# A change to a kernel

A Trainium2 kernel in Tile for eight cores. Each change is traced through the code before it is run; then its result is given, and at the end why.

## The inputs

From the reference program:

~~~python
kernel_name = 'mk_decoder_postln_d1_seqx_r4_b5c017'
~~~

The reference program's inputs, by name, type and shape, before any split over the cores:

~~~text
x: bfloat16 [16, 256, 512]
ctx_512: bfloat16 [16, 256, 128]
L0_attn_Wq: bfloat16 [512, 512]
L0_attn_bq: bfloat16 [512]
L0_attn_Wk: bfloat16 [512, 512]
L0_attn_bk: bfloat16 [512]
L0_attn_Wv: bfloat16 [512, 512]
L0_attn_bv: bfloat16 [512]
L0_attn_Wo: bfloat16 [512, 512]
L0_attn_bo: bfloat16 [512]
L0_ffn_w_gate: bfloat16 [2048, 512]
L0_ffn_w_up: bfloat16 [2048, 512]
L0_ffn_w_down: bfloat16 [512, 2048]
~~~

## The kernel

This version passes the check below.

~~~python
import numpy as np
import concourse.bass as bass
import concourse.tile as tile
from concourse import mybir
ALL = ("core_a", "core_b", "hbm")
F32 = mybir.dt.float32
BF = mybir.dt.bfloat16
F16 = mybir.dt.float16
ALU = mybir.AluOpType
ACT = mybir.ActivationFunctionType
AX = mybir.AxisListType
def input_shard_spec():
    return {
        "x": (ALL, None, None),
        "ctx_512": (ALL, None, None),
        "L0_ffn_w_gate": (ALL, None),
        "L0_ffn_w_up": (ALL, None),
        "L0_ffn_w_down": (None, ALL),
    }
def _hadamard(n):
    h = np.array([[1.0]], np.float32)
    while h.shape[0] < n:
        h = np.block([[h, h], [h, -h]])
    return h
def kernel(tc, ins, outs):
    nc = tc.nc
    groups = [list(range(8))]
    from concourse.libnrt import PhysicalAddress, get_dma_mask_from_physical, logical_to_physical_core_id
    def route(logical, node):
        me = logical_to_physical_core_id(logical, node & 1, trn_type="TRN2")
        p0 = logical_to_physical_core_id(logical - logical % 8, node & 1, trn_type="TRN2")
        return me, p0, get_dma_mask_from_physical(me, p0)
    incs = sum(bin(route(r, 0)[2]).count("1") for r in range(1, 8))
    x, ctx = ins["x"], ins["ctx_512"]
    wg, wu, wd = ins["L0_ffn_w_gate"], ins["L0_ffn_w_up"], ins["L0_ffn_w_down"]
    out = outs[0]
    h128 = _hadamard(128)
    h4 = _hadamard(4)
    hr = np.zeros((128, 4, 512), np.float32)
    for a in range(4):
        for m in range(4):
            hr[:, a, m * 128:(m + 1) * 128] = h4[a, m] * h128
    import ml_dtypes
    bfc = np.concatenate([np.eye(128, dtype=np.float32), hr.reshape(128, -1)], axis=1)
    bfc = bfc.astype(ml_dtypes.bfloat16)
    c_bf = nc.inline_tensor(bfc, name="c_bf")
    c_f16 = nc.inline_tensor(np.eye(128, dtype=np.float16), name="c_f16")
    from contextlib import ExitStack
    EPE, EACT, EDVE, EPOOL, ESP = (mybir.EngineType.PE, mybir.EngineType.Activation, mybir.EngineType.DVE,
                                   mybir.EngineType.Pool, mybir.EngineType.SP)
    es = ExitStack()
    cst = es.enter_context(tc.sbuf_pool(name="cst", bufs=1))
    ps = es.enter_context(tc.psum_pool(name="ps", bufs=1))
    slots = {}
    class Hd:
        def __init__(self, pool=None, make=None, t=None):
            self.pool, self.make, self.t = pool, make, t
            self.writers, self.users = [], []
            self.slot = None
    ops = []
    class Op:
        pass
    def op(eng, cost, fn, w=(), r=(), bonus=0.0, urgent=False, bank=None):
        o = Op()
        o.bank = bank
        o.urgent = urgent
        o.eng = eng if isinstance(eng, tuple) else (eng,)
        o.cost, o.fn, o.bonus, o.i = cost, fn, bonus, len(ops)
        o.deps = set()
        for h in r:
            o.deps.update(h.writers)
        o.new = [h for h in w if h.pool is not None and not h.users]
        for h in w:
            if h.pool is not None and h.writers:
                o.deps.add(h.writers[0])
            h.writers.append(o)
        o.uses = {*w, *r}
        for h in o.uses:
            h.users.append(o)
        o.succ = []
        for d in o.deps:
            d.succ.append(o)
        ops.append(o)
        return o
    LAT = 0.13
    LA, LP = 0.0, 12.0
    def run():
        seq, seen = [], set()
        def visit(o):
            if o not in seen:
                seen.add(o)
                for n in o.succ:
                    visit(n)
                seq.append(o)
        for o in ops:
            visit(o)
        for o in seq:
            o.cp = o.cost + max((s.cp + LAT for s in o.succ), default=0.0)
        for o in ops:
            o.prio = o.cp + o.bonus
            o.left = len(o.deps)
            o.ready = 0.0
        left = {}
        for o in ops:
            for h in o.uses:
                left[h] = left.get(h, 0) + 1
        free = {p: [(0.0, k) for k in range(n)] for p, n in slots.items()}
        engt = {}
        bank = {"w": 0.0, "r": 0.0}
        avail = [o for o in ops if o.left == 0]
        order = []
        while avail:
            best, cand = None, {}
            hold = {h.pool for o in avail if o.urgent and o.ready <= max(engt.values()) for h in o.new}
            for o in avail:
                if o.urgent:
                    if all(len(free[p]) >= sum(h.pool == p for h in o.new) for p in free) and o.ready <= max(engt.values()):
                        best = (None, o, o.ready)
                        break
                    continue
                t = max([o.ready] + [engt.get(e, 0.0) for e in o.eng])
                if o.bank:
                    t = max(t, bank["wr"[o.bank == "w"]])
                if any(h.pool in hold for h in o.new):
                    continue
                need = {}
                ok = True
                for h in o.new:
                    k = need.get(h.pool, 0)
                    fl = sorted(free[h.pool])
                    if k >= len(fl):
                        ok = False
                        break
                    t = max(t, fl[k][0])
                    need[h.pool] = k + 1
                if ok:
                    cand.setdefault(o.eng[0], []).append((t, o))
            if best is None and cand:
                pick = []
                for e, c in cand.items():
                    tm = min(t for t, _ in c) + 0.2
                    p1 = max((o.prio, -t, -o.i, o, t) for t, o in c if t <= tm)
                    c2 = [(o.prio, -t, -o.i, o, t) for t, o in c if t < p1[4] + min(p1[3].cost, LA) and o.prio > p1[0] + LP]
                    pick.append(max(c2) if c2 else p1)
                best = min(((t, -p, -i, o, t) for p, _, i, o, t in pick))[2:]
            if best is None:
                for o in avail:
                    if o.urgent and all(len(free[p]) >= sum(h.pool == p for h in o.new) for p in free):
                        best = (None, o, o.ready)
            if best is None:
                for o in avail:
                    print("STUCK", o.eng, o.fn.__name__, o.fn.__code__.co_firstlineno, [(h.pool) for h in o.new])
                for p in free:
                    if not free[p]: print("EMPTY", p)
            assert best is not None, "no slot"
            _, o, t = best
            avail.remove(o)
            for h in o.new:
                free[h.pool].sort()
                _, h.slot = free[h.pool].pop(0)
            end = t + o.cost
            for e in o.eng:
                engt[e] = engt.get(e, 0.0) + o.cost if o.urgent else end
            o.t0 = t
            if o.bank:
                bank[o.bank] = max(bank[o.bank], end + 0.16)
            order.append(o)
            for h in o.uses:
                left[h] -= 1
                if left[h] == 0 and h.pool is not None:
                    free[h.pool].append((max(u.t0 + u.cost for u in h.users) + LAT, h.slot))
            for s in o.succ:
                s.left -= 1
                s.ready = max(s.ready, end + (0.0 if s.eng == o.eng == ("PE",) else 0.06 if s.eng == o.eng else 0.16 if o.eng == ("PE",) else LAT))
                if s.left == 0:
                    avail.append(s)
        place()
        for h in placed:
            if not h.writers: continue
            w = h.writers[0]
            print("PRED", h.nm, w.eng[0], round(w.t0, 2), round(h.writers[-1].t0 + h.writers[-1].cost, 2))
        for o in order:
            for h in o.new:
                h.t = h.make(h.slot)
            o.fn()
        return max(o.t0 + o.cost for o in ops)
    def psum(kind, dt=F32, shape=(128, 512)):
        return Hd(kind, lambda k: ps.tile(list(shape), dt, tag=f"{kind}{k}", name=f"{kind}{k}"))
    slots["mm"] = 7
    slots["pv"] = 3
    slots["dp"] = 1
    pvt = []
    def third(k):
        if not pvt:
            pvt.append(ps.tile([128, 3, 8, 17], F32, tag="pv0", name="pv0"))
        return pvt[0][:, k]
    dyn = es.enter_context(tc.sbuf_pool(name="dyn", bufs=1))
    placed = []
    def nbytes(shape, dt):
        n = int(np.prod(shape[1:])) * (4 if dt == F32 else 2)
        return (n + 31) // 32 * 32
    def sb(tag, n, shape, dt=BF):
        slots[tag] = n
        h = Hd(tag, None)
        h.shape, h.dt, h.nm = list(shape), dt, f"{tag}_{len(placed)}"
        h.off = None
        placed.append(h)
        return h
    top = [0]
    def early(shape, dt, name):
        h = sb(name, 1, shape, dt)
        h.pool = None
        h.off = top[0]
        top[0] += nbytes(shape, dt)
        h.t = dyn.tile(h.shape, dt, name=name, offset=h.off)
        return h
    def place():
        done = []
        for h in placed:
            h.a = -1.0 if h.off is not None else min(u.t0 for u in h.users)
            h.z = max(u.t0 + u.cost for u in h.users) + 0.3
        for h in sorted(placed, key=lambda h: h.a):
            if h.off is None:
                n = nbytes(h.shape, h.dt)
                off = 0
                for q in sorted((q for q in done if q.z > h.a), key=lambda q: q.off):
                    if q.off - off >= n:
                        break
                    off = max(off, q.off + nbytes(q.shape, q.dt))
                h.off = off
                h.make = lambda k, h=h: dyn.tile(h.shape, h.dt, name=h.nm, offset=h.off)
            done.append(h)
        print("bytes", max(h.off + nbytes(h.shape, h.dt) for h in placed))
    def keep(shape, dt, name, pool=cst):
        return Hd(t=pool.tile(list(shape), dt, name=name))
    uid = [0]
    def small(shape=(128, 2), dt=F32):
        uid[0] += 1
        return keep(shape, dt, f"sm{uid[0]}")
    def d(n, mode=1.0, o=0.07):
        return n * 1.04e-3 / mode + o
    def a(n, o=0.07):
        return n * 0.833e-3 + o
    erl = cst
    xT = [early([128, 4, 256], BF, f"xT{i}") for i in range(2)]
    wT = {nm: early([128, 4, 512], BF, "t" + nm) for nm in ("Wq", "Wk", "Wv", "Wo")}
    ctxT = cst.tile([128, 512], BF, name="ctxT")
    raw = early([128, 3072], BF, "raw")
    bias = cst.tile([128, 4], BF, name="bias")
    brow = cst.tile([128, 2, 512], BF, name="brow")
    ident = keep([128, 128], BF, "ident")
    bof = cst.tile([128, 512], BF, name="bof")
    xnh = early([128, 4, 512], BF, "xn")
    xn = xnh.t
    ctn = cst.tile([128, 2, 2, 128], BF, name="ctn")
    kex = keep([128, 4, 8, 512], BF, "kex")
    hrt = keep([128, 4, 512], BF, "hrt")
    idf16 = keep([128, 128], F16, "idf16")
    kscr = nc.dram_tensor("kscr", [4, 2, 16, 512], BF)
    rv_ = raw.t
    sy = nc.sync
    with tc.manual_schedule(engines={EPOOL, ESP, EACT, EDVE}):
        sy.dma_start_transpose(xT[0].t[:], x[0, :, :])
        sy.dma_start_transpose(wT["Wk"].t[:], ins["L0_attn_Wk"][:, :])
        sy.dma_start_transpose(wT["Wv"].t[:], ins["L0_attn_Wv"][:, :])
        sy.dma_start_transpose(wT["Wq"].t[:], ins["L0_attn_Wq"][:, :])
        sy.dma_start_transpose(ctxT[:], ctx[:, :, :].rearrange("b t c -> (b t) c"))
        sy.dma_start(out=xn[:, 0:2, :], in_=x[0, :, :].rearrange("(s p) d -> p s d", p=128))
        sy.dma_start_transpose(xT[1].t[:], x[1, :, :])
        sy.dma_start_transpose(wT["Wo"].t[:], ins["L0_attn_Wo"][:, :])
        tbl = cst.tile([1, 2], F32, name="tbl")
        nc.vector.memset(tbl[:], 0.0)
        nc.scalar.activation(tbl[:, 1:2], tbl[:, 0:1], ACT.Exp)
        kz = kex.t[:].rearrange("p a b c -> p (a b c)").bitcast(mybir.dt.uint32)
        onesb = keep([128, 512], BF, "onesb")
        U32 = mybir.dt.uint32
        bz = brow[:].rearrange("p a f -> p (a f)").bitcast(U32)
        nc.vector.memset(onesb.t[:].bitcast(U32), 0x3F803F80)
        nc.vector.memset(bz, 0)
        nc.vector.memset(bz[32:64, :], 0x3D003D00)
        nc.vector.memset(kz[:, 0:2880], 0)
        kzf = kex.t[:].rearrange("p a b c -> p (a b c)").bitcast(F32)
        zero = cst.tile([128, 1], F32, name="zero")
        g = nc.gpsimd
        g.memset(zero[:], 0.0)
        nc.scalar.activation(kzf[:, 2880:5120], zero[:].to_broadcast([128, 2240]), ACT.Copy)
        for i, nm in enumerate(("bq", "bk")):
            g.dma_start(out=brow[0:1, i, :], in_=ins["L0_attn_" + nm][:].unsqueeze(0))
        g.dma_start(out=bias[:], in_=ins["L0_attn_bv"][:].rearrange("(t p) -> p t", p=128))
        g.dma_start(out=bof[:], in_=ins["L0_attn_bo"][:].unsqueeze(0).to_broadcast([128, 512]))
        g.memset(kz[:, 5120:8192], 0)
        vaug = keep([128, 2, 2, 8, 17], BF, "vaug")
        g.memset(vaug.t[:], 1.0)
        g.dma_start(out=kscr[:, :, :, :].rearrange("f j d t -> (f j d) t"), in_=ctxT[:])
        g.dma_start(out=ident.t[:], in_=c_bf[:, 0:128])
        sy.dma_start(out=ctn[:], in_=ctx[:, :, :].rearrange("b (t p) c -> p b t c", p=128))
        for j in range(4, 8):
            sy.dma_start(out=kex.t[16 * j:16 * j + 16, :, j, :], in_=kscr[:, j // 4, :, :].rearrange("f d t -> d f t"))
        sy.dma_start_transpose(rv_[:, 0:1024].rearrange("p (k i) -> p k i", k=4), wg[:, :])
        sy.dma_start_transpose(rv_[:, 1024:2048].rearrange("p (k i) -> p k i", k=4), wu[:, :])
        sy.dma_start_transpose(rv_[:, 2048:3072].rearrange("p (k i) -> p k i", k=2), wd[:, :])
        sy.dma_start(out=xn[:, 2:4, :], in_=x[1, :, :].rearrange("(s p) d -> p s d", p=128))
        sy.dma_start(out=hrt.t[:].rearrange("p a f -> p (a f)"), in_=c_bf[:, 128:])
        sy.dma_start(out=idf16.t[:], in_=c_f16[:])
    def ext(t, *hs):
        op("X%d" % len(ops), t, lambda: None, w=hs)
    op("ACT", 5.0, lambda: None, bonus=500)
    op("POOL", 9.5, lambda: None, bonus=500)
    ext(4.0, xT[0])
    ext(5.3, wT["Wk"])
    ext(7.5, wT["Wv"])
    ext(9.6, wT["Wq"])
    ext(15.0, wT["Wo"])
    ext(12.6, xT[1])
    ext(19.3, raw)
    kscrh = Hd()
    ext(12.5, kscrh)
    ext(25.0, hrt, idf16)
    ext(5.5, ident)
    vec, act, pe, gp = nc.vector, nc.scalar, nc.tensor, nc.gpsimd
    biasf = keep([128, 4], F32, "biasf")
    neg1 = keep([128, 1], F32, "neg1")
    nhalf = keep([128, 4], F32, "nhalf")
    ones = keep([128, 128], F32, "ones")
    def consts():
        vec.memset(nhalf.t[:], -0.5)
        vec.memset(neg1.t[:], -1.0)
        vec.memset(ones.t[:], 1.0)
    op("DVE", 4.7, consts, w=[nhalf, neg1, ones], bonus=500)
    def biases():
        vec.tensor_copy(biasf.t[:], bias[:])
    bh = Hd(t=bias)
    ext(4.5, bh)
    op("DVE", 0.1, biases, w=[biasf], r=[bh], bonus=500)
    ctnh = Hd(t=ctn)
    xnb = [Hd(), Hd()]
    ext(12.0, xnb[0])
    ext(16.5, ctnh)
    ext(23.0, xnb[1])
    xb = [sb("xb", 2, [128, 2, 512], F32) for b in range(2)]
    for b in range(2):
        for q in range(2):
            op("POOL", 1.1, lambda b=b, q=q: gp.tensor_tensor(xb[b].t[:, q, :], xn[:, 2 * b + q, :], bof[:], op=ALU.add), w=[xb[b]], r=[xnb[b], xnh], bonus=500 if b == 0 else 0)
        if b == 0:
            op("POOL", 0.6, lambda: gp.tensor_copy(vaug.t[:, :, :, :, 0:16].rearrange("p b t k d -> p (b t) k d"), ctn[:].rearrange("p b t (k d) -> p (b t) k d", d=16)), w=[vaug], r=[ctnh], bonus=20)
    def kexdma():
        for j in range(4):
            gp.dma_start(out=kex.t[16 * j:16 * j + 16, :, j, :], in_=kscr[:, j // 4, :, :].rearrange("f d t -> d f t"))
    kd = Hd()
    op("POOL", 2.2, kexdma, w=[kd], r=[kscrh], bonus=490)
    op("XK", 2.0, lambda: None, w=[kex], r=[kd])
    ksq = sb("ksq", 1, [128, 512], F32)
    op("ACT", 0.55, lambda: act.activation(ksq.t[:], ctn[:].rearrange("p b t c -> p (b t c)"), ACT.Square), w=[ksq], r=[ctnh], bonus=-40)
    kn = keep([128, 33], F32, "kn")
    def guard1():
        vec.tensor_reduce(out=kn.t[:, 0:32], in_=ksq.t[:].rearrange("p (g d) -> p g d", d=16), axis=AX.X, op=ALU.add)
        vec.tensor_reduce(out=kn.t[:, 32:33], in_=kn.t[:, 0:32], axis=AX.X, op=ALU.max)
        vec.tensor_scalar(kn.t[:, 32:33], kn.t[:, 32:33], 190.0, None, op0=ALU.is_gt)
    op("DVE", 0.95, guard1, w=[kn], r=[ksq], bonus=45)
    gps = psum("mm")
    op("PE", 0.1, lambda: pe.matmul(gps.t[0:1, 0:1], lhsT=ones.t[:, 0:1], rhs=kn.t[:, 32:33], start=True, stop=True), w=[gps], r=[kn, ones], bonus=62)
    gi = keep([1, 1], mybir.dt.int32, "gi")
    op("DVE", 0.1, lambda: vec.tensor_copy(gi.t[:], gps.t[0:1, 0:1]), w=[gi], r=[gps], bonus=62)
    flag = keep([1, 1], F32, "flagh")
    fl = []
    def loadflag():
        fl.append(nc.values_load(gi.t[0:1, 0:1], min_val=0, max_val=128))
    op(("PE", "ACT", "DVE", "POOL"), 0.15, loadflag, w=[flag], r=[gi], urgent=True)
    def layernorm(ys, outs_, tgt, bonus=0.0):
        for i, (yh, yv) in enumerate(ys):
            mv, st, rs_ = small((128, 2)), small((128, 6)), small((128, 1))
            op("DVE", 0.61, lambda st=st, yv=yv: vec.bn_stats(st.t[:], yv()), w=[st], r=[yh], bonus=bonus)
            def agg(st=st, mv=mv):
                vec.bn_aggr(mv.t[:], st.t[:])
                vec.tensor_scalar(mv.t[:, 1:2], mv.t[:, 1:2], 1e-5, None, op0=ALU.add)
            op("DVE", 0.22, agg, w=[mv], r=[st], bonus=bonus)
            op("POOL", 0.66, lambda mv=mv, rs_=rs_: gp.tensor_tensor(rs_.t[:], mv.t[:, 1:2], nhalf.t[:, 0:1], op=ALU.pow), w=[rs_], r=[mv, nhalf], bonus=bonus)
            op("DVE", 0.46, lambda i=i, yv=yv, mv=mv, rs_=rs_: vec.tensor_scalar(outs_[i](), yv(), mv.t[:, 0:1], rs_.t[:, 0:1], op0=ALU.subtract, op1=ALU.mult), w=[tgt[i]], r=[yh, rs_, mv], bonus=bonus)
    x1 = [keep([128, 2, 512], BF, f"x1_{b}") for b in range(2)]
    x1h = [[Hd(), Hd()] for b in range(2)]
    x1T = [keep([128, 4, 256], BF, f"x1T{b}") for b in range(2)]
    x1Th = [[Hd(), Hd()] for b in range(2)]
    y2 = [keep([128, 512], F32, f"y2_{u}") for u in range(4)]
    B_LIN, B_ATT, B_PRE, B_GATE, B_TAIL = (70.0, 35.0), (40.0, 30.0, 20.0, 10.0), (35.0, 33.0, 28.0, 25.0), (10.0, 8.0, 4.0, 2.0), (9.0, 6.0, 3.0, 0.0)
    def transposes(sh, src, dh, dst, evac, bonus):
        tp = psum("mm", BF, (128, 4, 128))
        def tr():
            for k in range(4):
                pe.transpose(tp.t[:, k, :], src(k), ident.t[:])
        op("PE", 0.27, tr, w=[tp], r=[sh, ident], bonus=bonus)
        if evac == "ACT":
            op("ACT", a(512), lambda: act.copy(dst(), tp.t[:]), w=[dh], r=[tp], bonus=bonus)
        else:
            op("DVE", d(512, 2), lambda: vec.tensor_copy(dst(), tp.t[:]), w=[dh], r=[tp], bonus=bonus)
    def warm():
        wp = ps.tile([128, 512], F32, tag="mm6", name="mm6")
        for _ in range(9):
            pe.matmul(wp[:], lhsT=onesb.t[:, 0:128], rhs=onesb.t[:], start=True, stop=True)
    op("PE", 3.9, warm, r=[onesb], bonus=500)
    def linattn(b):
        bo_ = B_LIN[b]
        cT = sb("cT", 2, [128, 4, 256])
        def proj(nm, ft):
            pp = psum("mm", F32, (128, 256))
            def f():
                for k in range(4):
                    pe.matmul(pp.t[:], lhsT=wT[nm].t[:, k, ft * 128:(ft + 1) * 128], rhs=xT[b].t[:, k, :], start=(k == 0), stop=(k == 3 and nm == "Wv"))
                if nm != "Wv":
                    pe.matmul(pp.t[:], lhsT=brow[:, int(nm == "Wk"), ft * 128:(ft + 1) * 128], rhs=onesb.t[:, 0:256], start=False, stop=True)
            op("PE", (0.54 if nm == "Wv" else 0.66), f, w=[pp], r=[wT[nm], xT[b], bh, onesb], bonus=bo_)
            return pp
        for ft in range(4):
            ph = {}
            for i, nm in ((1, "Wk"), (0, "Wq")):
                pp = proj(nm, ft)
                e = sb("e", 3, [128, 256])
                op("ACT", 0.36, lambda e=e, pp=pp: act.activation(e.t[:], pp.t[:], ACT.Exp, bias=neg1.t[:, 0:1]), w=[e], r=[pp, neg1], bonus=bo_)
                p_ = ph[nm] = sb("ph" + nm, 8, [128, 256])
                op("DVE", 0.34, lambda p_=p_, pp=pp, e=e: vec.scalar_tensor_tensor(p_.t[:], e.t[:], 1.0, pp.t[:], op0=ALU.min, op1=ALU.max), w=[p_], r=[pp, e], bonus=bo_)
            pv = proj("Wv", ft)
            kv = sb("kv", 4, [128, 256])
            if b == 0:
                va = sb("va", 2, [128, 256])
                op("ACT", 0.36, lambda va=va, pv=pv, ft=ft: act.activation(va.t[:], pv.t[:], ACT.Identity, bias=biasf.t[:, ft:ft + 1]), w=[va], r=[pv, biasf], bonus=bo_)
                op("DVE", 0.2, lambda kv=kv, va=va, k_=ph["Wk"]: vec.tensor_tensor(kv.t[:], va.t[:], k_.t[:], op=ALU.mult), w=[kv], r=[va, ph["Wk"]], bonus=bo_)
            else:
              op("DVE", 0.40, lambda kv=kv, pv=pv, k_=ph["Wk"], ft=ft: vec.scalar_tensor_tensor(kv.t[:], pv.t[:], biasf.t[:, ft:ft + 1], k_.t[:], op0=ALU.add, op1=ALU.mult), w=[kv], r=[pv, ph["Wk"], biasf], bonus=bo_)
            cu = sb("cu", 4, [128, 256])
            op("DVE", 0.58, lambda kv=kv, cu=cu: vec.tensor_tensor_scan(cu.t[:], onesb.t[:, 0:256], kv.t[:], 0.0, op0=ALU.mult, op1=ALU.add), w=[cu], r=[kv, onesb], bonus=bo_)
            op("DVE", 0.20, lambda cu=cu, q_=ph["Wq"], ft=ft: vec.tensor_tensor(cT.t[:, ft, :], q_.t[:], cu.t[:], op=ALU.mult), w=[cT], r=[cu, ph["Wq"]], bonus=bo_)
        ys = []
        for s in range(2):
            o_ = psum("mm")
            def wo(s=s, o_=o_):
                for k in range(4):
                    pe.matmul(o_.t[:], lhsT=cT.t[:, k, s * 128:(s + 1) * 128], rhs=wT["Wo"].t[:, k, :], start=(k == 0), stop=(k == 3))
            op("PE", 1.055, wo, w=[o_], r=[cT, wT["Wo"]], bonus=bo_)
            y = sb("y", 3, [128, 512], F32)
            op("DVE", 0.61, lambda y=y, o_=o_, s=s: vec.scalar_tensor_tensor(y.t[:], o_.t[:], 32.0 ** -0.5, xb[b].t[:, s, :], op0=ALU.mult, op1=ALU.add), w=[y], r=[o_, xb[b]], bonus=bo_)
            ys.append((y, lambda y=y: y.t[:]))
        layernorm(ys, [lambda s=s: x1[b].t[:, s, :] for s in range(2)], x1h[b], bo_)
        for s in range(2):
            transposes(x1h[b][s], lambda k, s=s: x1[b].t[:, s, k * 128:(k + 1) * 128], x1Th[b][s], lambda s=s: x1T[b].t[:, :, s * 128:(s + 1) * 128], "DVE", bo_)
    exps = []
    chain, chain2, attn = Hd(), Hd(), Hd()
    G = {nm: keep(sh, dt, nm) for nm, sh, dt in (("gP", [128, 2, 256], BF), ("gT", [128, 2, 2, 128], BF), ("gqf", [128, 128], BF), ("gkf", [128, 8, 256], BF), ("gm", [128, 2], F32), ("gat", [128, 2, 16], F32))}
    PVB = 10
    def attention(u):
        b, s = u // 2, u % 2
        bo_ = B_ATT[u]
        ts = slice(s * 128, (s + 1) * 128)
        for ft in range(4):
            po = Hd("pv", third)
            for pr in range(2):
                kvh = 2 * ft + pr
                ex = [sb("ex", 12, [128, 4, 128]) for _ in range(2)]
                for tt in range(2):
                    sc = psum("mm", F32, (128, 4, 128))
                    def scf(sc=sc, tt=tt, ft=ft, pr=pr):
                        for h in range(4):
                            pe.matmul(sc.t[:, h, :], lhsT=kex.t[:, ft, 4 * pr + h, b * 256 + tt * 128:b * 256 + tt * 128 + 128],
                                      rhs=x1T[b].t[:, ft, ts], start=True, stop=True)
                    op("PE", 0.265, scf, w=[sc, chain], r=[kex, x1Th[b][s], chain], bonus=bo_ + 3)
                    exps.append(op("ACT", a(512), lambda e=ex[tt], sc=sc: act.activation(e.t[:], sc.t[:], ACT.Exp, scale=0.25), w=[ex[tt]], r=[sc], bonus=bo_))
                def pv(ex=ex, po=po, kvh=kvh, pr=pr):
                    for h in range(4):
                        for tt in range(2):
                            pe.matmul(po.t[:, 4 * pr + h, :], lhsT=ex[tt].t[:, h, :], rhs=vaug.t[:, b, tt, kvh, :], start=(tt == 0), stop=(tt == 1))
                op("PE", 0.19, pv, w=[po, chain2], r=[*ex, vaug, chain2], bonus=bo_ + PVB, bank="w")
            fs = slice(ft * 128, ft * 128 + 128)
            rc = small((128, 8))
            op("DVE", 0.13, lambda po=po, rc=rc: vec.reciprocal(rc.t[:], po.t[:, :, 16]), w=[rc], r=[po], bonus=bo_ + PVB, bank="r")
            at = sb("at", 3, [128, 8, 16], F32)
            op("DVE", 0.21, lambda po=po, rc=rc, at=at: vec.tensor_tensor(at.t[:], po.t[:, :, 0:16], rc.t[:].unsqueeze(2).to_broadcast([128, 8, 16]), op=ALU.mult), w=[at], r=[rc, po], bonus=bo_ + PVB, bank="r")
            op("DVE", 0.21, lambda at=at, fs=fs: vec.tensor_tensor(y2[u].t[:, fs], at.t[:].rearrange("p h d -> p (h d)"), x1[b].t[:, s, fs], op=ALU.add), w=[y2[u], attn], r=[at, x1h[b][s]], bonus=bo_ + PVB)
        gs, gt, gq = psum("mm", F32, (128, 2, 256)), psum("mm", BF, (128, 2, 2, 128)), psum("mm", F32, (128, 2, 17))
        gP, gT, gqf, gkf, gm, gat = (G[k] for k in ("gP", "gT", "gqf", "gkf", "gm", "gat"))
        def fallback():
            with tc.If(fl[0] > 0):
                with tc.For_i(0, 4, 1) as ft:
                    vec.tensor_copy(gqf.t[:], x1T[b].t[:, bass.ds(ft, 1), ts].rearrange("p a f -> p (a f)"))
                    vec.tensor_copy(gkf.t[:], kex.t[:, bass.ds(ft, 1), :, b * 256:b * 256 + 256].rearrange("p a v f -> p (a v) f"))
                    for r in range(4):
                        for v in range(2):
                            pe.matmul(gs.t[:, v, :], lhsT=gqf.t[:], rhs=gkf.t[:, 2 * r + v, :], start=True, stop=True)
                        vec.tensor_reduce(out=gm.t[:], in_=gs.t[:], axis=AX.X, op=ALU.max)
                        vec.tensor_scalar(gm.t[:], gm.t[:], -0.25, None, op0=ALU.mult)
                        for v in range(2):
                            act.activation(gP.t[:, v, :], gs.t[:, v, :], ACT.Exp, scale=0.25, bias=gm.t[:, v:v + 1])
                        for v in range(2):
                            for tt in range(2):
                                pe.transpose(gt.t[:, v, tt, :], gP.t[:, v, tt * 128:(tt + 1) * 128], ident.t[:])
                        vec.tensor_copy(gT.t[:], gt.t[:])
                        for v in range(2):
                            for tt in range(2):
                                pe.matmul(gq.t[:, v, :], lhsT=gT.t[:, v, tt, :], rhs=vaug.t[:, b, tt, bass.ds(2 * ft + r // 2, 1), :], start=(tt == 0), stop=(tt == 1))
                        vec.reciprocal(gm.t[:], gq.t[:, :, 16])
                        vec.tensor_tensor(gat.t[:], gq.t[:, :, 0:16], gm.t[:].unsqueeze(2).to_broadcast([128, 2, 16]), op=ALU.mult)
                        c0 = ft * 128 + r * 32
                        vec.tensor_tensor(y2[u].t[:, bass.ds(c0, 32)], gat.t[:].rearrange("p h d -> p (h d)"), x1[b].t[:, s, bass.ds(c0, 32)], op=ALU.add)
        op(("PE", "ACT", "DVE", "POOL"), 0.2, fallback, w=[y2[u], gs, gt, gq], r=[flag, y2[u], kex, vaug, x1Th[b][s], x1h[b][s], ident], bonus=bo_, urgent=True)
    mine = keep([128, 3072], BF, "mine")
    wall = [keep([128, 8, 2048], BF, "wallA"), keep([128, 8, 1024], BF, "wallB")]
    ws = keep([128, 4], F32, "ws")
    wsh = keep([128, 2], F32, "wsh")
    def weights():
        B_ = 60.0
        wsum = keep([128, 3], F32, "wsum")
        for i in range(3):
            op("ACT", a(1024) + 0.1, lambda i=i: act.activation(mine.t[:, i * 1024:(i + 1) * 1024], raw.t[:, i * 1024:(i + 1) * 1024], ACT.Abs, accum_out=wsum.t[:, i:i + 1]), w=[wsum, mine], r=[raw], bonus=B_)
        sps = psum("mm")
        op("PE", 0.1, lambda: pe.matmul(sps.t[0:2, 0:3], lhsT=ones.t[:, 0:2], rhs=wsum.t[:], start=True, stop=True), w=[sps], r=[wsum, ones], bonus=B_)
        smine = keep([2, 4], F32, "smine")
        def cp():
            vec.memset(smine.t[:], 0.0)
            vec.tensor_copy(smine.t[:, 0:3], sps.t[0:2, 0:3])
        op("DVE", 0.2, cp, w=[smine], r=[sps], bonus=B_)
        sall = keep([2, 8, 4], F32, "sall")
        def bc0():
            with tc.collective(replica_groups=groups, shared_outs=[sall.t[:]], sems=1) as cc:
                (rs,) = cc.sems
                cc.remote_dma_broadcast_einops(sall.t[:], smine.t[:], remote_sem=rs, repeat="R p f -> S p R f")
                cc.wait_inc(rs, 16, acquire=[sall.t[:]])
        s_ = Hd()
        op("POOL", 0.5, bc0, w=[s_], r=[smine], bonus=B_)
        op("XS", 4.0, lambda: None, w=[sall], r=[s_], bonus=B_)
        bps = psum("mm")
        op("PE", 0.1, lambda: pe.matmul(bps.t[:, 0:32], lhsT=ones.t[0:1, :], rhs=sall.t[0:1, :, :].rearrange("p r f -> p (r f)"), start=True, stop=True), w=[bps], r=[sall], bonus=B_)
        ws4 = keep([128, 4], F32, "ws4")
        wsi = keep([128, 4], F32, "wsi")
        def sc_():
            vec.tensor_reduce(out=ws4.t[:], in_=bps.t[:, 0:32].rearrange("p (r f) -> p f r", r=8), axis=AX.X, op=ALU.add)
            vec.tensor_scalar(ws.t[:], ws4.t[:], 1.0 / (2048 * 512), 1e-5, op0=ALU.mult, op1=ALU.max)
            vec.reciprocal(wsi.t[:], ws.t[:])
            vec.tensor_scalar(wsh.t[:, 0:1], ws.t[:, 0:1], 0.5, None, op0=ALU.mult)
            vec.tensor_scalar(wsh.t[:, 1:2], ws.t[:, 1:2], wsh.t[:, 0:1], None, op0=ALU.mult)
        op("DVE", 0.55, sc_, w=[ws, wsi], r=[bps], bonus=B_)
        q_ = [Hd(), Hd()]
        for i in range(3):
            def qf(i=i):
                sl = slice(i * 1024, (i + 1) * 1024)
                vec.tensor_scalar(mine.t[:, sl], raw.t[:, sl], wsi.t[:, i:i + 1], 192.0, op0=ALU.mult, op1=ALU.add)
                vec.tensor_scalar(mine.t[:, sl], mine.t[:, sl], 193.0, 191.0, op0=ALU.min, op1=ALU.max)
                vec.tensor_scalar(mine.t[:, sl], mine.t[:, sl], -192.0, None, op0=ALU.add)
            op("DVE", 1.25, qf, w=[q_[i // 2]], r=[wsi, raw, mine], bonus=B_ - 5 * (i // 2))
        wcc = []
        def bc1(i, lo, hi):
            if i == 0:
                wcc.append(tc.collective(replica_groups=groups, shared_outs=[wall[0].t[:], wall[1].t[:]], sems=2))
                wcc.append(wcc[0].__enter__())
            cc = wcc[1]
            cc.remote_dma_broadcast_einops(wall[i].t[:], mine.t[:, lo:hi], remote_sem=cc.sems[i], repeat="R p f -> S p R f")
            if i == 1:
                for k in range(2):
                    cc.wait_inc(cc.sems[k], 16, acquire=[wall[k].t[:]])
                wcc[0].__exit__(None, None, None)
        w_ = [Hd(), Hd()]
        x0 = Hd()
        op("POOL", 0.5, lambda: bc1(0, 0, 2048), w=[w_[0]], r=[q_[0]], bonus=B_)
        op("XW0", 12.5, lambda: None, w=[x0], r=[w_[0]], bonus=B_)
        op("XW2", 0.1, lambda: None, w=[wall[0]], r=[x0, w_[1]], bonus=B_)
        op("POOL", 0.5, lambda: bc1(1, 2048, 3072), w=[w_[1]], r=[q_[1], w_[0]], bonus=B_)
        op("XW1", 18.5, lambda: None, w=[wall[1]], r=[w_[1]], bonus=B_ - 30)
    fin = [keep([128, 512], BF, f"fin{t}") for t in range(4)]
    ov = out[:, :, :].rearrange("(r b) (s p) d -> r (b s) p d", r=8, p=128)
    oall = cst.tile([128, 4, 8, 512], BF, name="oall")
    box = {}
    def emit(t):
        if not box:
            box["cc"] = es.enter_context(tc.collective(replica_groups=groups, shared_outs=[oall[:]], sems=4))
        cc = box["cc"]
        first = not box.get("f")
        box["f"] = True
        for arm in tc.SwitchCoreId([EPOOL, ESP], n=256):
            rank = arm.logical % 8
            if rank == 0:
                nc.sync.dma_start(out=ov[0, t, :, :], in_=fin[t].t[:])
                if first:
                    cc.wait_entry_barrier(synchronizes=[oall[:]])
                cc.wait_inc(cc.sems[t], incs, acquire=[oall[:, t, :, :]])
                nc.sync.dma_start(out=ov[1:8, t, :, :].rearrange("r p d -> p r d"), in_=oall[:, t, 1:8, :])
            else:
                me, p0, m = route(arm.logical, arm.node_id_4)
                assert me == arm.pa.phys
                pa = PhysicalAddress.from_phys(p0, node_id=arm.node_id_4)
                cc.remote_dma(oall[:, t, rank, :], fin[t].t[:], remote_sem=cc.sems[t], pid=pa.pnc, routing_id=pa.rid, dma_engine_mask=m)
    IST = ("POOL", "POOL", "POOL", None)
    TANH = (True, False, False, False)
    def ffn(u):
        b = u // 2
        bo_ = B_PRE[u]
        x2, x2T, xqT = sb("x2", 4, [128, 512]), sb("x2T", 2, [128, 4, 128]), sb("xqT", 3, [128, 4, 128])
        layernorm([(y2[u], lambda: y2[u].t[:])], [lambda: x2.t[:]], [x2], bo_)
        xh1, xh = sb("xh1", 2, [128, 2, 2, 128]), sb("xh", 2, [128, 2, 2, 128])
        def h4x():
            xa = x2.t[:].rearrange("p (a f) -> p a f", a=2)
            h1 = xh1.t[:].rearrange("p a b f -> p a (b f)")
            vec.tensor_tensor(h1[:, 0], xa[:, 0], xa[:, 1], op=ALU.add)
            vec.tensor_tensor(h1[:, 1], xa[:, 0], xa[:, 1], op=ALU.subtract)
            vec.tensor_tensor(xh.t[:, :, 0], xh1.t[:, :, 0], xh1.t[:, :, 1], op=ALU.add)
            vec.tensor_tensor(xh.t[:, :, 1], xh1.t[:, :, 0], xh1.t[:, :, 1], op=ALU.subtract)
        op("DVE", 0.95, h4x, w=[xh1, xh], r=[x2], bonus=bo_)
        transposes(xh, lambda k: xh.t[:, k // 2, k % 2, :], x2T, lambda: x2T.t[:], ("DVE", "ACT")[b], bo_)
        hp = psum("mm")
        pam, pac, pri, pdq = small((128, 1)), small((128, 1)), small((128, 1)), small((128, 1))
        def hf():
            for k in range(4):
                pe.matmul(hp.t[:, k * 128:(k + 1) * 128], lhsT=x2T.t[:, k, :], rhs=hrt.t[:, 0, 0:128], start=True, stop=True)
        op("PE", 0.265, hf, w=[hp], r=[x2T, hrt], bonus=bo_)
        op("DVE", 0.6, lambda: vec.tensor_reduce(out=pam.t[:], in_=hp.t[:], axis=AX.X, op=ALU.max, apply_absolute_value=True), w=[pam], r=[hp], bonus=bo_)
        def smf():
            vec.tensor_scalar(pac.t[:], pam.t[:], 1e-5 * 512 ** 0.5, 1.0 / 127.0, op0=ALU.max, op1=ALU.mult)
            vec.reciprocal(pri.t[:], pac.t[:])
            vec.tensor_scalar(pdq.t[:], pac.t[:], 512 ** -0.5, None, op0=ALU.mult)
        op("DVE", 0.35, smf, w=[pac, pri, pdq], r=[pam], bonus=bo_)
        q16 = sb("q16", 2, [128, 512], F16)
        if b == 0:
            op("DVE", d(512) + 0.05, lambda: vec.tensor_scalar(q16.t[:], hp.t[:], pri.t[:, 0:1], 1536.0, op0=ALU.mult, op1=ALU.add), w=[q16], r=[hp, pri], bonus=bo_)
        else:
            op("ACT", a(512) + 0.1, lambda: act.activation(q16.t[:], hp.t[:], ACT.Copy, bias=1536.0, scale=pri.t[:]), w=[q16], r=[hp, pri], bonus=bo_)
        xq = sb("xq", 2, [128, 512])
        op("DVE", 0.28, lambda: vec.tensor_scalar(xq.t[:], q16.t[:], -1536.0, pdq.t[:, 0:1], op0=ALU.add, op1=ALU.mult), w=[xq], r=[q16, pdq], bonus=bo_)
        transposes(xq, lambda k: xq.t[:, k * 128:(k + 1) * 128], xqT, lambda: xqT.t[:], ("DVE", "ACT")[b], bo_)
        bo_ = B_GATE[u]
        cur = []
        for r in (0, 2, 1, 3):
            pair = [psum("mm", F32, (128, 2, 2, 128)) for _ in range(2)]
            for off in (0, 1024):
                gq_ = pair[off // 1024]
                def gf(gq_=gq_, off=off, r=r):
                    for v in range(2):
                        for i in range(2):
                            for k in range(4):
                                pe.matmul(gq_.t[:, v, i, :], lhsT=wall[0].t[:, r + 4 * v, off + k * 256 + i * 128:off + k * 256 + i * 128 + 128], rhs=xqT.t[:, k, :], start=(k == 0), stop=(k == 3))
                op("PE", 1.055, gf, w=pair if off == 0 else [gq_], r=[xqT, wall[0]], bonus=bo_)
            sg = sb("sg", 3, [128, 2, 2, 128])
            hT = sb("hT", 14, [128, 2, 2, 128])
            if TANH[u]:
                th = sg
                tanhs.append(op("ACT", a(512, 0.16), lambda th=th, g_=pair[0]: act.activation(th.t[:], g_.t[:], ACT.Tanh, scale=wsh.t[:, 0:1]), w=[th], r=[pair[0], ws], bonus=bo_))
                gt_ = sb("gt", 2, [128, 2, 2, 128])
                op("DVE", d(512) + 0.05, lambda gt_=gt_, th=th, g_=pair[0]: vec.scalar_tensor_tensor(gt_.t[:], th.t[:], 1.0, g_.t[:], op0=ALU.add, op1=ALU.mult), w=[gt_], r=[th, pair[0]], bonus=bo_)
                ug = sb("ug", 2, [128, 2, 2, 128])
                op("ACT", a(512, 0.16), lambda ug=ug, u_=pair[1]: act.activation(ug.t[:], u_.t[:], ACT.Copy, scale=wsh.t[:, 1:2]), w=[ug], r=[pair[1], ws], bonus=bo_)
                op("DVE", d(512, 2), lambda hT=hT, ug=ug, gt_=gt_: vec.tensor_tensor(hT.t[:], ug.t[:], gt_.t[:], op=ALU.mult), w=[hT], r=[ug, gt_], bonus=bo_)
            else:
                si = op("ACT", a(512, 0.16), lambda sg=sg, g_=pair[0]: act.activation(sg.t[:], g_.t[:], ACT.Silu, scale=ws.t[:, 0:1]), w=[sg], r=[pair[0], ws], bonus=bo_)
                silus.append(si)
                ug = sb("ug", 2, [128, 2, 2, 128])
                op("ACT", a(512, 0.16), lambda ug=ug, u_=pair[1]: act.activation(ug.t[:], u_.t[:], ACT.Copy, scale=ws.t[:, 1:2]), w=[ug], r=[pair[1], ws], bonus=bo_)
                op("DVE", d(512, 2), lambda hT=hT, ug=ug, sg=sg: vec.tensor_tensor(hT.t[:], ug.t[:], sg.t[:], op=ALU.mult), w=[hT], r=[ug, sg], bonus=bo_)
            if IST[u]:
                hi = sb("hT", 14, [128, 2, 2, 128])
                en = gp if IST[u] == "POOL" else vec
                def bi(hi=hi, hT=hT, en=en):
                    en.tensor_tensor(hi.t[:, :, 0], hT.t[:, :, 0], hT.t[:, :, 1], op=ALU.add)
                    en.tensor_tensor(hi.t[:, :, 1], hT.t[:, :, 0], hT.t[:, :, 1], op=ALU.subtract)
                op(IST[u], 1.2 if IST[u] == "POOL" else 2 * d(256, 2), bi, w=[hi], r=[hT], bonus=bo_)
                hT = hi
            h4 = sb("hT", 14, [128, 2, 2, 128])
            def b4(h4=h4, hT=hT):
                vec.tensor_tensor(h4.t[:, 0], hT.t[:, 0], hT.t[:, 1], op=ALU.add)
                vec.tensor_tensor(h4.t[:, 1], hT.t[:, 0], hT.t[:, 1], op=ALU.subtract)
            op("DVE", 2 * d(256, 2), b4, w=[h4], r=[hT], bonus=bo_)
            cur.append(h4)
        for last, pairs in ((False, ((0, 1), (2, 3))), (True, ((0, 2), (1, 3)))):
            nxt = [None] * 4
            for i0, i1 in pairs:
                lo, hi = cur[i0], cur[i1]
                n2 = [sb("hf", 8, [128, 2, 2, 128]) if last else sb("hT", 14, [128, 2, 2, 128]) for _ in range(2)]
                def bf(n2=n2, lo=lo, hi=hi):
                    vec.tensor_tensor(n2[0].t[:], lo.t[:], hi.t[:], op=ALU.add)
                    vec.tensor_tensor(n2[1].t[:], lo.t[:], hi.t[:], op=ALU.subtract)
                op("DVE", 2 * d(512, 2), bf, w=n2, r=[lo, hi], bonus=bo_)
                nxt[i0], nxt[i1] = n2
            cur = nxt
        hcur = {r: (cur[(0, 2, 1, 3)[r % 4]], r // 4) for r in range(8)}
        bs = B_TAIL[u]
        t = u
        if True:
            am2, ac, ri, dq = small((128, 4)), small((128, 1)), small((128, 1)), small((128, 1))
            yp = [psum("mm", F32, (128, 2, 256)) for _ in range(4)]
            for half in range(4):
                def hm(half=half, yp=yp):
                    for j in range(2):
                        for k in range(2):
                            hh, v = hcur[2 * half + j]
                            if IST[u]:
                                pe.matmul(yp[half].t[:, j, k * 128:(k + 1) * 128], lhsT=hh.t[:, v, k, :], rhs=hrt.t[:, 0, 0:128], start=True, stop=True)
                                continue
                            pe.matmul(yp[half].t[:, j, :], lhsT=hh.t[:, v, k, :], rhs=hrt.t[:, k, 0:256], start=(k == 0), stop=(k == 1))
                op("PE", 0.265 if IST[u] else 0.527, hm, w=yp if half == 0 else [yp[half]], r=[hcur[2 * half + j][0] for j in range(2)] + [hrt], bonus=bs)
                op("DVE", d(512), lambda half=half, yp=yp, am2=am2: vec.tensor_reduce(out=am2.t[:, half:half + 1], in_=yp[half].t[:].rearrange("p a b -> p (a b)"), axis=AX.X, op=ALU.max, apply_absolute_value=True), w=[am2], r=[yp[half]], bonus=bs)
            def sm1(am2=am2, ac=ac, ri=ri):
                vec.tensor_reduce(out=ac.t[:], in_=am2.t[:], axis=AX.X, op=ALU.max)
                vec.tensor_scalar(ac.t[:], ac.t[:], 1e-5 * 2048 ** 0.5, 1.0 / 127.0, op0=ALU.max, op1=ALU.mult)
                vec.reciprocal(ri.t[:], ac.t[:])
            op("DVE", 0.3, sm1, w=[ac, ri], r=[am2], bonus=bs)
            op("DVE", 0.1, lambda ac=ac, dq=dq: vec.tensor_scalar(dq.t[:], ac.t[:], ws.t[:, 2:3], 2048 ** -0.5, op0=ALU.mult, op1=ALU.mult), w=[dq], r=[ac, ws], bonus=bs)
            hqT = []
            for half in range(2):
                hq = sb("hq", 8, [128, 1024], F16)
                for q in range(2):
                    if t == 3 and half == 1:
                        op("DVE", d(512) + 0.06, lambda hq=hq, half=half, yp=yp, ri=ri, q=q: vec.tensor_scalar(hq.t[:, q * 512:(q + 1) * 512], yp[2 * half + q].t[:].rearrange("p a b -> p (a b)"), ri.t[:, 0:1], 1536.0, op0=ALU.mult, op1=ALU.add), w=[hq], r=[yp[2 * half + q], ri], bonus=bs)
                        continue
                    op("ACT", a(512) + 0.1, lambda hq=hq, half=half, yp=yp, ri=ri, q=q: act.activation(hq.t[:, q * 512:(q + 1) * 512], yp[2 * half + q].t[:].rearrange("p a b -> p (a b)"), ACT.Copy, bias=1536.0, scale=ri.t[:]), w=[hq], r=[yp[2 * half + q], ri], bonus=bs)
                tp = psum("mm", F16, (128, 8, 128))
                def tq(tp=tp, hq=hq):
                    for j in range(8):
                        pe.transpose(tp.t[:, j, :], hq.t[:, j * 128:(j + 1) * 128], idf16.t[:])
                op("PE", 0.53, tq, w=[tp], r=[hq, idf16], bonus=bs)
                hT_ = sb("hqT", 8, [128, 8, 128])
                if t < 2 or (t == 3 and half == 0):
                    op("ACT", a(1024), lambda hT_=hT_, tp=tp: act.activation(hT_.t[:], tp.t[:], ACT.Copy, bias=-1536.0), w=[hT_], r=[tp], bonus=bs)
                else:
                    op("DVE", d(1024, 2), lambda hT_=hT_, tp=tp: vec.tensor_scalar(hT_.t[:], tp.t[:], -1536.0, None, op0=ALU.add), w=[hT_], r=[tp], bonus=bs)
                hqT.append(hT_)
            dp = Hd("dp", lambda k: ps.tile([128, 512], F32, tag="pv0", name="pv0")) if u % 2 == 0 else psum("mm")
            dch = Hd()
            for half in range(4):
                def df(half=half, dp=dp, hqT=hqT):
                    for j in range(4):
                        a_ = 4 * half + j
                        pe.matmul(dp.t[:], lhsT=hqT[half // 2].t[:, a_ % 8, :], rhs=wall[1].t[:, a_ // 2, (a_ % 2) * 512:(a_ % 2 + 1) * 512], start=(a_ == 0), stop=(a_ == 15))
                op("PE", 1.05, df, w=[dp, dch], r=[hqT[half // 2], wall[1], dch, attn], bonus=bs)
            y3 = sb("y", 3, [128, 512], F32)
            op("DVE", 0.62, lambda y3=y3, dp=dp, dq=dq: vec.scalar_tensor_tensor(y3.t[:], dp.t[:], dq.t[:], x2.t[:], op0=ALU.mult, op1=ALU.add), w=[y3], r=[dp, dq, x2], bonus=bs)
            layernorm([(y3, lambda y3=y3: y3.t[:])], [lambda t=t: fin[t].t[:]], [fin[t]], bs)
            op("POOL", 1.0, lambda t=t: emit(t), r=[fin[t]], bonus=bs)
    silus, tanhs = [], []
    linattn(0)
    weights()
    linattn(1)
    for u in range(4):
        attention(u)
    for u in range(4):
        ffn(u)
    table = keep([1, 2], F32, "table")
    def silu_table():
        act.activation(table.t[:, 1:2], tbl[:, 0:1], ACT.Silu)
    tb = op("ACT", 1.5, silu_table, w=[table], bonus=60)
    for e in exps + tanhs:
        tb.deps.add(e)
        e.succ.append(tb)
    for si in silus:
        si.deps.add(tb)
        tb.succ.append(si)
    with tc.manual_schedule(engines={EPE, EACT, EDVE, EPOOL}):
        total = run()
    print("scheduled", total)
    es.close()
~~~

## The check

Each version is built for the chip and then run in the instruction-level simulator with its race detector on. The run must end, and the outputs must be finite and agree with the reference within bounds. A version can fail by a data race, a semaphore race, a deadlock, NaN or inf, wrong values, a read of memory that it has not written, or a refusal by the build. The simulator fills memory that was never written with NaN and refuses most reads of bytes that still belong to an earlier tile. Tile gives a tile its slot at its first write; tiles of one tag take their slots in the order in which the code first writes them, while other ready work may be reordered; a deadlock over slots is found when the kernel is built.

## Change 1, to the kernel above

~~~diff
--- before.py
+++ after.py
@@ -372,9 +372,8 @@
             op("DVE", 0.61, lambda st=st, yv=yv: vec.bn_stats(st.t[:], yv()), w=[st], r=[yh], bonus=bonus)
             def agg(st=st, mv=mv):
                 vec.bn_aggr(mv.t[:], st.t[:])
-                vec.tensor_scalar(mv.t[:, 1:2], mv.t[:, 1:2], 1e-5, None, op0=ALU.add)
-            op("DVE", 0.22, agg, w=[mv], r=[st], bonus=bonus)
-            op("POOL", 0.66, lambda mv=mv, rs_=rs_: gp.tensor_tensor(rs_.t[:], mv.t[:, 1:2], nhalf.t[:, 0:1], op=ALU.pow), w=[rs_], r=[mv, nhalf], bonus=bonus)
+            op("DVE", 0.13, agg, w=[mv], r=[st], bonus=bonus)
+            op("POOL", 0.66, lambda mv=mv, rs_=rs_: gp.tensor_scalar(rs_.t[:], mv.t[:, 1:2], 1e-5, -0.5, op0=ALU.add, op1=ALU.pow), w=[rs_], r=[mv], bonus=bonus)
             op("DVE", 0.46, lambda i=i, yv=yv, mv=mv, rs_=rs_: vec.tensor_scalar(outs_[i](), yv(), mv.t[:, 0:1], rs_.t[:, 0:1], op0=ALU.subtract, op1=ALU.mult), w=[tgt[i]], r=[yh, rs_, mv], bonus=bonus)
     x1 = [keep([128, 2, 512], BF, f"x1_{b}") for b in range(2)]
     x1h = [[Hd(), Hd()] for b in range(2)]
~~~

### Trace

1. The diff has one hunk, inside `layernorm`.
   - `agg` loses the DVE `tensor_scalar` that adds 1e-5 to `mv[:, 1:2]`, and its modelled cost goes from 0.22 to 0.13.
   - The Pool op changes from `gp.tensor_tensor(... nhalf ... pow)` to `gp.tensor_scalar(rs_, mv[:, 1:2], 1e-5, -0.5, op0=add, op1=pow)`, and `nhalf` leaves its read list.
   - Buffers touched are `mv` [128,2], `rs_` [128,1] and `nhalf` [128,4], all F32 in SBUF. No PSUM bank, explicit semaphore or pool tag is named.

2. Arithmetic. `bn_stats` fills `st` [128,6], and `bn_aggr` fills `mv` with the mean in column 0 and the variance in column 1. Before, DVE stored var+1e-5 and Pool raised it to `nhalf`, which `vec.memset(nhalf.t[:], -0.5)` sets. Now op0 gives var+1e-5 and op1 gives (var+1e-5)^-0.5. Are the immediates in the right order? The call is positional: input, first scalar, second scalar. The kernel's own `vec.tensor_scalar(mine.t[:, sl], raw.t[:, sl], wsi.t[:, i:i + 1], 192.0, op0=ALU.mult, op1=ALU.add)` has the same layout, so 1e-5 goes with add and -0.5 with pow. The base is positive even at zero variance, so no NaN or inf arises there.

3. Does anything else read column 1 expecting epsilon to be present? The final normalisation takes `mv.t[:, 0:1]` and `rs_.t[:, 0:1]` only. `mv` is allocated separately for each call by `small`. First trip: `linattn(0)`, i=0, target `x1[0][:, 0, :]`. Middle trip: the layernorm in `ffn(1)` into `x2`. Last trip: `ffn(3)` on `y3` into `fin[3]`. All three read `rs_` from the new op, so the value is equal apart from rounding.

4. Writers and ordering. `mv` is written by `bn_aggr` on DVE, read by Pool for the variance and by DVE for the mean. The scheduler edge is `w=[rs_], r=[mv]`, with `agg` in `mv.writers`, so emission places `agg` first. Tile then sees a read after write on `mv` and makes the semaphore. The removed `tensor_scalar` was an in-place DVE access to `mv`; its removal leaves one writer instead of two, and no hand-written wait belonged to it. The DVE neighbour after `bn_aggr` may be any ready op; its dependencies remain tracked by access.

5. Operand legality. Pool must not touch PSUM: `mv` and `rs_` come from `small`, which uses `keep` in `cst`, an SBUF pool. Both operands are F32, [128,1], starting at partition 0; the column-1 address is 4 bytes in, which is element-aligned. Both scalars are immediates, and the Trainium skill says an immediate on the Vector engine is fp32. Is pow accepted in a Pool `tensor_scalar`? The preceding version issued pow on Pool through `tensor_tensor`, so the engine evaluates that ALU op on two tensors; the Trainium skill does not say which ALU ops Pool's `tensor_scalar` form takes. This point remains as a residual refusal risk, with no printed line against it.

6. `nhalf` left without a reader. It still sits in `w=[nhalf, neg1, ones]` of `consts`, so `h.users` is nonempty, and it has `pool=None`, so nothing returns to `free`. It is not in `placed`, so `place()` ignores it. A written but unread 16-byte-per-partition tile takes space as before.

7. Schedule effects. `run()` orders everything from costs, so 0.09 less per `agg` shifts critical paths and start times, and may reorder emission. Could slots run out ("no slot")? Pools `mm` (7), `pv` (3) and `dp` (1) are handed out only if free, and multi-slot claims such as `w=yp if half == 0` take all slots at once. Pool-lifetime dependencies are unchanged, and the edge set loses only `nhalf`. A tiny time shift could alter who claims a slot first, but nothing printed points to a cycle.

8. Space. `place()` picks `off` from predicted lifetimes, so offsets may move. Persistent `cst` tiles are unchanged in count and size. The peak of `dyn` cannot be formed without running the schedule, and no tile grew. A wrongly predicted lifetime only makes overlapping tiles, whose reuse Tile orders from their accesses.

9. Collectives. `bc0`, `bc1` and `emit` keep their data chains: `bc1(1)` reads `w_[0]`, and `emit(t)` reads `fin[t]`. Every core builds the same order, so the `cc.wait_inc` counts of 16 and `incs` are untouched. Layernorm ops on Pool between the two `bc1` calls were already allowed by the earlier graph.

10. Weighing. No certain fault appears. The riskiest new access is Pool's read of `mv.t[:, 1:2]` straight after `bn_aggr`, closed by `r=[mv]` together with Tile's tracked dependency. The residual risks are a build refusal of the pow form and a schedule-driven slot or space failure. The forecast is a pass.

Verdict before the run: it passes the check (chance of passing: 76 in 100).

### Result

The version was refused by the build.

~~~text
AssertionError: tensor_scalar on nc.gpsimd: op0=add and op1=pow must each be one of bypass, add, subtract, mult, max, min, is_equal, is_gt, is_ge, is_le, is_lt, the Pool engine's TENSOR_SCALAR op set (neuron-cc: NCC_IXCG966 "Instruction engine check failed (Pool)"; a bit-vector op pair is a Vector-engine-only form there, NCC_IBIR766). not_equal and the bit-vector ops run on nc.vector.tensor_scalar; divide, pow, mod and abs_max on neither engine's tensor_scalar
~~~

## Trying a fix

Step 5 raised this risk: the build refuses `op1=pow` in Pool's `tensor_scalar`; `op0=add` is listed. A repair needs the add there and pow through `tensor_tensor` with `nhalf`, as before the change, which keeps epsilon off DVE. No other printed Pool line uses `tensor_scalar`; DVE's form also excludes pow.

~~~diff
--- before.py
+++ after.py
@@ -374,5 +374,8 @@
                 vec.bn_aggr(mv.t[:], st.t[:])
             op("DVE", 0.13, agg, w=[mv], r=[st], bonus=bonus)
-            op("POOL", 0.66, lambda mv=mv, rs_=rs_: gp.tensor_scalar(rs_.t[:], mv.t[:, 1:2], 1e-5, -0.5, op0=ALU.add, op1=ALU.pow), w=[rs_], r=[mv], bonus=bonus)
+            def rstd(mv=mv, rs_=rs_):
+                gp.tensor_scalar(rs_.t[:], mv.t[:, 1:2], 1e-5, None, op0=ALU.add)
+                gp.tensor_tensor(rs_.t[:], rs_.t[:], nhalf.t[:, 0:1], op=ALU.pow)
+            op("POOL", 0.75, rstd, w=[rs_], r=[mv, nhalf], bonus=bonus)
             op("DVE", 0.46, lambda i=i, yv=yv, mv=mv, rs_=rs_: vec.tensor_scalar(outs_[i](), yv(), mv.t[:, 0:1], rs_.t[:, 0:1], op0=ALU.subtract, op1=ALU.mult), w=[tgt[i]], r=[yh, rs_, mv], bonus=bonus)
     x1 = [keep([128, 2, 512], BF, f"x1_{b}") for b in range(2)]
~~~

Pool now adds 1e-5 into `rs_` with a listed op and raises it in place through the accepted `tensor_tensor` form. Both instructions use the same partitions, and Tile tracks the dependency on `rs_`. The modelled costs 0.13 and 0.75 sum to the old 0.88, but engine loads shift, so a changed order or an empty slot remains possible. The omitted `op1` on Pool is a smaller risk. A pass is likely. Chance of passing: 85 in 100.

The patched version passed the check.

The run confirms that the build accepts add in Pool's `tensor_scalar` followed by pow in `tensor_tensor`, with `nhalf` and in place on `rs_`, and that this schedule finds its slots; it was not run on a chip. The patch cures the fault for the check. It gives up the single fused Pool instruction and the dropped `nhalf` read, and keeps the epsilon off DVE. The repair did not need the add on Pool: the kernel before the change had it on DVE and passed. No other printed line needs mending.

## Why change 1 failed

The set of allowed ALU ops belongs to the instruction form on its engine, and the build checks both ops of the form. The rule comes from the message. Before the change these lines were safe because the exponent stood in a tensor, so the power went through the two-tensor form, while the epsilon was added in a form that allows add.

On a chip. The build refuses this version, so no program exists and nothing reaches a chip.

The trace in hindsight. Step 5 asked "Is pow accepted in a Pool `tensor_scalar`?" and had only evidence from the other form: "the engine evaluates that ALU op on two tensors". Acceptance in `tensor_tensor` shows nothing about `tensor_scalar`. The question was the right one, but it was left as a residual risk and then outweighed in step 10, which named the `mv` read as the riskiest access.

The printed code held a hint: the power was written with an `nhalf` tensor filled with -0.5 for a constant exponent, and the epsilon took a separate DVE instruction. Every `tensor_scalar` in the kernel before the change uses add, subtract, mult, min, max or is_gt; none uses pow. That points at the restriction but does not prove it.

The refused call is made by `o.fn()`, which `run()` reaches only after its loop has handed out every slot and `place()` every offset. So the "no slot" assertion of step 7 had already held with the costs 0.13 and 0.66. Whether those offsets fit the memory (step 8), and whether Tile could meet the waits of that order, stayed untested. The patched version passed with the costs 0.13 and 0.75, which may give another order. Step 8 is too easy about a wrongly predicted lifetime. For tiles placed by offset that overlap, Tile keeps the first writes in program order and makes each wait for the last use of the tiles written earlier on its bytes. That is harmless where the last use can come before the new first write; where it depends on that write, the wait cannot be met.

To carry over. When a change folds a `tensor_tensor` with a constant operand into a `tensor_scalar`, check each ALU op against the set of that instruction form on its engine. Pow in the tensor form does not carry over: by the message, neither Pool's nor the Vector engine's `tensor_scalar` takes it.
